# A change to a kernel

A Trainium2 kernel in Tile. Each change is traced through the code before it is run; then its result is given, and at the end why.

## The inputs

From the reference program:

~~~python
kernel_name = 'mk_prb_d1_jaxref_r4_2cd30c'
def setup_inputs(seed: int=0):
    np.random.seed(seed)
    _w = jnp.asarray
    def _L0_attn_setup():
        import jax, jax.numpy as jnp
        import numpy as np
        NUM_HEADS = 16
        HIDDEN = 256
        HEAD_DIM = HIDDEN // NUM_HEADS
        B, L = (1, 512)
        key = jax.random.key(seed)
        ks = jax.random.split(key, 5)
        scale = 1.0 / np.sqrt(HIDDEN)
        x = jax.random.normal(ks[0], (B, L, HIDDEN), dtype=jnp.float32)
        Wq = jax.random.normal(ks[1], (HIDDEN, HIDDEN), dtype=jnp.float32) * scale
        Wk = jax.random.normal(ks[2], (HIDDEN, HIDDEN), dtype=jnp.float32) * scale
        Wv = jax.random.normal(ks[3], (HIDDEN, HIDDEN), dtype=jnp.float32) * scale
        Wo = jax.random.normal(ks[4], (HIDDEN, HIDDEN), dtype=jnp.float32) * scale
        return {'x': x, 'Wq': Wq, 'Wk': Wk, 'Wv': Wv, 'Wo': Wo}
    _L0_attn_in = _L0_attn_setup()
    def _L0_ffn_setup():
        import jax, jax.numpy as jnp
        import numpy as np
        B, S, H, I, E, TOP_K = (1, 512, 256, 512, 8, 2)
        key = jax.random.key(seed)
        ks = jax.random.split(key, 6)
        x = jax.random.normal(ks[0], (B, S, H), dtype=jnp.float32)
        Wr = jax.random.normal(ks[1], (H, E), dtype=jnp.float32) * (1.0 / np.sqrt(H))
        br = jnp.zeros((E,), dtype=jnp.float32)
        W1 = jax.random.normal(ks[2], (E, H, I), dtype=jnp.float32) * (1.0 / np.sqrt(H))
        W3 = jax.random.normal(ks[3], (E, H, I), dtype=jnp.float32) * (1.0 / np.sqrt(H))
        W2 = jax.random.normal(ks[4], (E, I, H), dtype=jnp.float32) * (1.0 / np.sqrt(I))
        return {'x': x, 'Wr': Wr, 'br': br, 'W1': W1, 'W3': W3, 'W2': W2}
    _L0_ffn_in = _L0_ffn_setup()
    _d = {'L0_attn_x': _L0_attn_in['x'], 'L0_attn_Wq': _L0_attn_in['Wq'], 'L0_attn_Wk': _L0_attn_in['Wk'], 'L0_attn_Wv': _L0_attn_in['Wv'], 'L0_attn_Wo': _L0_attn_in['Wo'], 'L0_ffn_Wr': _L0_ffn_in['Wr'], 'L0_ffn_br': _L0_ffn_in['br'], 'L0_ffn_W1': _L0_ffn_in['W1'], 'L0_ffn_W3': _L0_ffn_in['W3'], 'L0_ffn_W2': _L0_ffn_in['W2']}
    _x0 = _d['L0_attn_x']
    _d['L0_attn_x'] = jax.random.normal(jax.random.fold_in(jax.random.key(seed), 1), (8, 1024, 256), dtype=_x0.dtype)
    del _x0
    return _d
~~~

## The kernel

This version passes the check below. Parts that the changes do not touch are left out, as marked.

~~~python
from contextlib import ExitStack
import concourse.bass as bass
import concourse.tile as tile
from concourse import mybir
from concourse._compat import with_exitstack
from concourse.masks import make_identity
F32 = mybir.dt.float32
I32 = mybir.dt.int32
AF = mybir.ActivationFunctionType
ALU = mybir.AluOpType
AX = mybir.AxisListType
P = 128
HEADS = 16
HD = 16
HALF = P // HD
PAIR = 2 * HD
EPS_NORM = 1e-5
EPS_DEN = 1e-6
@with_exitstack
def tile_attention_moe(
# ... lines 21 to 29 left out
    w1: bass.AP,
    w3: bass.AP,
    w2: bass.AP,
    out: bass.AP,
):
    nc = tc.nc
    B, L, H = x.shape
    E, _, I = w1.shape
    KC = H // P
    IC = I // P
    TB = 512
    NCH = TB // P
    N = B * L
    NBLK = N // TB
    BLK_PER_SEQ = L // TB
    NT = N // P
# ... lines 46 to 56 stand in the diff
    dram = ctx.enter_context(tc.tile_pool(name="dram", bufs=1, space=bass.MemoryType.DRAM))
    one = ctx.enter_context(tc.tile_pool(name="one", bufs=1))
    two = ctx.enter_context(tc.tile_pool(name="two", bufs=2))
    four = ctx.enter_context(tc.tile_pool(name="four", bufs=4))
    masked = ctx.enter_context(tc.tile_pool(name="masked", bufs=8))
# ... lines 62 to 82 stand in the diff
    wr_sb = const.tile([P, KC, E], F32, name="wr_sb")
    br_sb = const.tile([P, E], F32, name="br_sb")
    nc.scalar.dma_start(out=wr_sb, in_=wr.rearrange("(k p) e -> p k e", p=P))
    nc.scalar.dma_start(out=br_sb, in_=br.partition_broadcast(P))
    nc.scalar.dma_start(out=wq_sb, in_=wqT.rearrange("(k p) o -> p k o", p=P))
    nc.scalar.dma_start(out=wkv_sb[:, :, 0, :], in_=wkT.rearrange("(k p) o -> p k o", p=P))
    nc.scalar.dma_start(out=wkv_sb[:, :, 1, :], in_=wvT.rearrange("(k p) o -> p k o", p=P))
    nc.scalar.dma_start(out=wo_sb, in_=woT.rearrange("(k p) o -> p k o", p=P))
    ident = const.tile([P, P], F32, name="ident")
    make_identity(nc, ident)
    causal = const.tile([P, P], F32, name="causal")
    nc.gpsimd.memset(causal, 1.0)
    nc.gpsimd.affine_select(
        out=causal, in_=causal, pattern=[[1, P]], compare_op=ALU.is_ge,
        fill=0.0, base=0, channel_multiplier=-1,
    )
    before = const.tile([P, P], F32, name="before")
# ... lines 100 to 104 left out
    ones = const.tile([P, P], F32, name="ones")
    nc.gpsimd.memset(ones, 1.0)
    own = const.tile([P, HALF], F32, name="own")
    nc.gpsimd.memset(own, 1.0)
    nc.gpsimd.affine_select(
        out=own, in_=own, pattern=[[-HD, HALF]], compare_op=ALU.is_ge,
        fill=0.0, base=0, channel_multiplier=1,
    )
    nc.gpsimd.affine_select(
        out=own, in_=own, pattern=[[HD, HALF]], compare_op=ALU.is_ge,
        fill=0.0, base=HD - 1, channel_multiplier=-1,
    )
    def iota(name, n, step, base, mult):
        it = const.tile([P, n], F32, name=name)
        nc.gpsimd.iota(
            it, pattern=[[step, n]], base=base, channel_multiplier=mult,
# ... lines 121 to 127 stand in the diff
    for j in range(2):
        nc.gpsimd.iota(
            entry[:, bass.ts(j, NT), 0], pattern=[[P, NT]], base=1, channel_multiplier=1,
            allow_small_or_imprecise_dtypes=True,
        )
    count = f_one.tile([P, E, 1], F32, name="count")
    nc.gpsimd.iota(
        count[:, :, 0], pattern=[[N, E]], base=0, channel_multiplier=0,
        allow_small_or_imprecise_dtypes=True,
    )
    neg_half = const.tile([P, NCH], F32, name="neg_half")
    nc.gpsimd.memset(neg_half, -0.5)
    par = const.tile([P, 2], F32, name="par")
    nc.vector.tensor_reduce(
        par, own.rearrange("p (r a) -> p a r", a=2), op=ALU.add, axis=AX.X
    )
    heads = const.tile([P, P], F32, name="heads")
# ... lines 145 to 192 stand in the diff
                nc.tensor.transpose(
# ... lines 194 to 203 stand in the diff
                nc.tensor.matmul(
                    lg_ps[:, c, :], lhsT=xnT[:, k, bass.ts(c, P)], rhs=wr_sb[:, k, :],
                    start=(k == 0), stop=(k == KC - 1),
                )
        nc.vector.tensor_tensor(
# ... lines 209 to 219 stand in the diff
        tiles = slice(a * NCH, b * NCH)
        def work(name, *shape):
            return f_three.tile([P, *shape], F32, tag=f"w{len(shape)}", name=name)
        desc_b = desc.unsqueeze(1).to_broadcast([P, n, E])
        lg = lg_all[:, tiles, :]
        hits, best = [], []
        for j in range(2):
            best.append(f_two.tile([P, n], F32, tag=f"best{j}", name="best"))
            nc.vector.tensor_reduce(best[j], lg, op=ALU.max, axis=AX.X)
            same = work("same", n, E)
            nc.vector.tensor_tensor(
                same, lg, best[j].unsqueeze(2).to_broadcast([P, n, E]), ALU.is_equal
            )
            nc.vector.tensor_tensor(same, same, desc_b, ALU.mult)
            first = work("first", n)
            nc.vector.tensor_reduce(first, same, op=ALU.max, axis=AX.X)
            hits.append(f_two.tile([P, n, E], F32, tag=f"hit{j}", name="hit"))
            nc.vector.tensor_tensor(
                hits[j], desc_b, first.unsqueeze(2).to_broadcast([P, n, E]), ALU.is_equal
            )
            if j == 0:
                rest = work("rest", n, E)
# ... lines 242 to 255 left out
        tot = f_two.tile([P, E, n], F32, tag="tot", name="tot")
        nc.vector.tensor_copy(tot, cnt_ps[:, 1])
        pos = f_two.tile([P, E, n], F32, tag="pos", name="pos")
        reset = new[:, :, 0:n]
        if n < MOST:
            reset = f_one.tile([P, E, n], F32, tag="reset", name="reset")
            nc.vector.tensor_copy(reset, new[:, :, 0:n])
        nc.vector.tensor_tensor_scan(
            pos.rearrange("p e t -> p (e t)"), reset.rearrange("p e t -> p (e t)"),
            tot.rearrange("p e t -> p (e t)"), 0.0, ALU.mult, ALU.add,
        )
        nc.vector.tensor_tensor(tot, pos, tot, ALU.subtract)
        nc.vector.tensor_tensor(tot, tot, count.to_broadcast([P, E, n]), ALU.add)
        nc.vector.tensor_tensor(count, count, pos[:, :, n - 1 : n], ALU.add)
        nc.vector.tensor_tensor(pos, cnt_ps[:, 0], tot, ALU.add)
# ... lines 271 to 277 stand in the diff
        nc.vector.tensor_tensor(diff, best[1], best[0], ALU.subtract)
        nc.scalar.activation(diff, diff, AF.Exp)
        den2 = work("den2", n)
        nc.vector.tensor_scalar(den2, diff, 1.0, None, ALU.add)
        wt = work("wt", n)
        nc.vector.reciprocal(wt, den2)
        nc.vector.tensor_copy(entry[:, tiles, 1], wt)
# ... lines 285 to 291 stand in the diff
            i = j * NT + T
            nc.gpsimd.indirect_dma_start(
                out=maps_d[(2 * T + j) % MAPS][:, :],
                out_offset=bass.IndirectOffsetOnAxis(ap=slot_i[:, i : i + 1], axis=0),
                in_=entry[:, i, :], in_offset=None,
            )
        del unmapped[:n]
    def other_tokens():
        rank_ps = ps_y.tile([P, 2, E], F32, tag="y", name="rank_ps")
        nc.tensor.matmul(
            rank_ps.rearrange("p t e -> p (t e)"), lhsT=before,
            rhs=others.rearrange("p t e -> p (t e)"), start=True, stop=False,
            skip_group_check=True,
        )
        nc.tensor.matmul(
            rank_ps[:, 1, :], lhsT=ones, rhs=others[:, 0, :], start=False, stop=True,
            skip_group_check=True,
        )
        rank = f_one.tile([P, 2, E], F32, name="rank")
        nc.vector.tensor_copy(rank, rank_ps)
        other = f_one.tile([P, E], F32, name="other")
# ... lines 313 to 319 stand in the diff
                )
                nc.tensor.matmul(
                    num_ps[:, e : e + 1], lhsT=at, rhs=entry[:, T, 0:1],
                    start=(T == 0), stop=(T == 1),
# ... lines 324 to 416 stand in the diff
        nc.scalar.activation(neg[:, :n], neg[:, :n], AF.Exp, scale=-1.0)
        nc.vector.scalar_tensor_tensor(dst, z, 0.0, neg[:, :n], ALU.max, ALU.add)
    def own_v(va, c, a, b):
        pairs = va[:, c, a:b].rearrange("p g s d -> p g (s d)")
# ... lines 421 to 436 stand in the diff
            for k in range(KC):
                nc.tensor.matmul(
                    z, lhsT=wq_sb[:, k, bass.ts(o, P)], rhs=xnT[:, k, :],
                    start=(k == 0), stop=(k == KC - 1),
                )
            elu1(qT[:, o, :], z, TB)
            for a in range(2):
                nc.scalar.mul(qm[:, o, a, :], qT[:, o, :], par[:, a : a + 1])
            yield
        for c in range(NCH):
            z = ps_mm.tile([P, 2, H], F32, tag="mm", name="zkv")
            for k in range(KC):
                nc.tensor.matmul(
                    z.rearrange("p a h -> p (a h)"),
                    lhsT=xnT[:, k, bass.ts(c, P)],
# ... lines 452 to 460 left out
        fresh = t % BLK_PER_SEQ == 0
        qks = []
        for o in range(KC):
            tp = ps_t.tile([P, TB], F32, tag="t", name="tp")
# ... lines 465 to 485 left out
    def scores(t, c):
        qT, qm, kT, kn, va, rden = blocks[t]
        first = t % BLK_PER_SEQ == 0 and c == 0
        last = t % BLK_PER_SEQ == BLK_PER_SEQ - 1 and c == NCH - 1
        span = bass.ts(c, P)
        s_ps = [ps_mm.tile([P, KC, 2, P], F32, tag="mm", name="s_ps") for r in range(4)]
        for hh in range(KC):
            for r in range(4):
                rows = slice(32 * r, 32 * r + 32)
# ... lines 495 to 519 left out
    def weigh(t, c, s_sb, before_c):
        qT, qm, kT, kn, va, rden = blocks[t]
        first = t % BLK_PER_SEQ == 0 and c == 0
        span = bass.ts(c, P)
        o_ps = ps_t.tile([P, KC, P], F32, tag="t", name="o_ps")
        if not first:
            for hh in range(KC):
                nc.tensor.matmul(
                    o_ps[:, hh, :], lhsT=before_c[:, hh, :], rhs=qT[:, hh, span],
                    start=(hh == 0), stop=False, skip_group_check=True,
                )
        for hh in range(KC):
            for a in range(2):
                for r in range(4):
                    nc.tensor.matmul(
                        o_ps[32 * r : 32 * r + 32, hh, :],
                        lhsT=va[:, c, 4 * hh + r, a, :],
                        rhs=s_sb[r][:, 2 * hh + a, :],
                        start=(first and a == 0), stop=(a == 1), skip_group_check=True,
                    )
        oT = two.tile([P, KC, P], F32, tag="oT", name="oT")
        nc.vector.scalar_tensor_tensor(
            oT, rden[:, :, span], 1.0 / EPS_DEN, o_ps, ALU.min, ALU.mult
# ... lines 543 to 594 stand in the diff
        waiting = scores(t, 0)
        yield
        for c in range(NCH):
# ... lines 598 to 640 stand in the diff
        for k in range(KC):
# ... lines 642 to 658 stand in the diff
        for s in range(2):
            ps = ps_mm.tile([P, IC, P], F32, tag="mm", name="gu_ps")
            for i in range(IC):
                for k in range(KC):
                    nc.tensor.matmul(
                        ps[:, i, :], lhsT=w13[:, s, k, bass.ts(i, P)], rhs=xgT[j][:, k, :],
# ... lines 665 to 694 stand in the diff
            ffn_weights(j + 2)
        if j < NF:
            ffn_hidden(j)
        if j + 1 < NF:
# ... lines 699 to 739 stand in the diff
    import concourse.bacc as _bacc
    import concourse.tile as _tile
    from concourse import mybir as _mybir
    from concourse.bass_utils import run_bass_kernel_spmd as _run
    given = {
        "x": inputs["L0_attn_x"],
        "wqT": _np.asarray(inputs["L0_attn_Wq"]).T,
        "wkT": _np.asarray(inputs["L0_attn_Wk"]).T,
        "wvT": _np.asarray(inputs["L0_attn_Wv"]).T,
        "woT": _np.asarray(inputs["L0_attn_Wo"]).T,
# ... lines 750 to 753 left out
        "w2": inputs["L0_ffn_W2"],
# ... lines 755 to 757 left out
    for name, a in given.items():
        a = _np.ascontiguousarray(a)
        arrays[f"in_{name}_dram"] = a
        args.append(nc.dram_tensor(f"in_{name}_dram", a.shape, _mybir.dt.from_np(a.dtype), kind="ExternalInput").ap())
    shape, dtype = _OUT
    args.append(nc.dram_tensor("out_0_dram", shape, _mybir.dt.from_np(_np.dtype(dtype)), kind="ExternalOutput").ap())
# ... lines 764 to 767 left out
~~~

## The check

Each version is built for the chip and then run in the instruction-level simulator with its race detector on. The run must end, and the outputs must be finite and agree with the reference within bounds. A version can fail by a data race, a semaphore race, a deadlock, NaN or inf, wrong values, a read of memory that it has not written, or a refusal by the build. The simulator fills memory that was never written with NaN and refuses most reads of bytes that still belong to an earlier tile. Tile gives a tile its slot at its first write; tiles of one tag take their slots in the order in which the code first writes them, while other ready work may be reordered; a deadlock over slots is found when the kernel is built. The race detector takes semaphore waits and drains, with what follows from them, as order. Queue order serves between TensorE's matmuls and transposes, except in the row-tile case below; on another engine it does not order a compute instruction's write after an earlier compute instruction's read, whatever the distance. It also counts as data races, when nothing orders them, two engines on one PSUM bank and 32-partition quadrant, reads included; two matmuls from different row tiles of one tiling mode into one bank and quadrant; and two Pool instructions in which different Q7 cores both read or both write the same 16 partitions, the cores being counted from each operand's start partition. A wait on an engine's compute instruction covers its earlier compute instructions. Most reads of SBUF or PSUM bytes last written under another tensor's name are refused, padding included.

## Change 1, to the kernel above

~~~diff
--- before.py
+++ after.py
@@ -46,11 +46,15 @@
     NS = 2 * NT
     assert NS == P
     NF = NS + E - 1
-    NFP = NF + 1
+    FB = 4
+    FT = FB * NCH
+    N1 = (2 * FT * P - E * (P - 1) + P - 1) // P
+    N2 = NF - N1
+    assert N2 <= P
     MAPS = 4
     ROWS = N // P
-    MROWS = (E - 1) * ROWS + NFP
-    ROUNDS = {1: 0, 4: 2, 7: 5, 10: 8, 13: 11, 15: 14}
+    MROWS = E * ROWS + P
+    ROUND = 2
     xf = x.flatten_outer_dims().rearrange("(t c p) h -> t p c h", p=P, c=NCH)
     of = out.flatten_outer_dims().rearrange("(t c p) h -> t p c h", p=P, c=NCH)
     const = ctx.enter_context(tc.tile_pool(name="const", bufs=1))
@@ -62,21 +66,33 @@
     ps_mm = ctx.enter_context(tc.tile_pool(name="ps_mm", bufs=4, space=bass.MemoryType.PSUM))
     ps_y = ctx.enter_context(tc.tile_pool(name="ps_y", bufs=2, space=bass.MemoryType.PSUM))
     ps_t = ctx.enter_context(tc.tile_pool(name="ps_t", bufs=2, space=bass.MemoryType.PSUM))
-    front = ctx.enter_context(ExitStack())
-    f_one = front.enter_context(tc.tile_pool(name="f_one", bufs=1))
-    f_two = front.enter_context(tc.tile_pool(name="f_two", bufs=2))
-    f_three = front.enter_context(tc.tile_pool(name="f_three", bufs=3))
-    f_four = front.enter_context(tc.tile_pool(name="f_four", bufs=4))
+    f_one = ctx.enter_context(tc.tile_pool(name="f_one", bufs=1))
+    f_two = ctx.enter_context(tc.tile_pool(name="f_two", bufs=2))
+    f_three = ctx.enter_context(tc.tile_pool(name="f_three", bufs=3))
+    f_x = ctx.enter_context(tc.tile_pool(name="f_x", bufs=3))
+    early = ctx.enter_context(ExitStack())
+    e_one = early.enter_context(tc.tile_pool(name="e_one", bufs=1))
+    e_two = early.enter_context(tc.tile_pool(name="e_two", bufs=2))
+    xn1_d = dram.tile([FT * P, H], F32, name="xn1_d")
     xn_d = dram.tile([N, H], F32, name="xn_d")
     xnT_d = dram.tile([NBLK, P, KC * TB], F32, name="xnT_d")
     maps_d = [dram.tile([MROWS * P, 2], F32, name=f"map{i}_d") for i in range(MAPS)]
+    xn1_f = xn1_d.rearrange("(t c p) h -> t p c h", p=P, c=NCH)
     xn_f = xn_d.rearrange("(t c p) h -> t p c h", p=P, c=NCH)
     out_rows = out.flatten_outer_dims()
+    xbs = {}
+    for t in range(FB):
+        xbs[t] = e_one.tile([P, NCH, H], F32, name=f"xb{t}")
+        nc.sync.dma_start(out=xbs[t], in_=xf[t])
     def load_x(t):
-        xb = f_four.tile([P, NCH, H], F32, tag="xb", name=f"xb{t}")
-        nc.sync.dma_start(out=xb, in_=xf[t])
-        return xb
-    xbs = {t: load_x(t) for t in range(3)}
+        xbs[t] = f_x.tile([P, NCH, H], F32, tag="xb", name=f"xb{t}")
+        nc.scalar.dma_start(out=xbs[t], in_=xf[t])
+    w2_sb = const.tile([P, E * IC * H], F32, name="w2_sb")
+    w2_v = w2_sb.rearrange("p (e c h) -> p e c h", e=E, c=IC)
+    for e in range(E):
+        last_w2 = nc.sync.dma_start(
+            out=w2_v[:, e], in_=w2[e].rearrange("(c p) h -> p c h", p=P)
+        )
     wq_sb = const.tile([P, KC, H], F32, name="wq_sb")
     wkv_sb = const.tile([P, KC, 2, H], F32, name="wkv_sb")
     wo_sb = const.tile([P, KC, H], F32, name="wo_sb")
@@ -121,7 +137,7 @@
             allow_small_or_imprecise_dtypes=True,
         )
         return it
-    cols = iota("cols", NFP, 1, 0, 0)
+    cols = iota("cols", P, 1, 0, 0)
     desc = iota("desc", E, -1, E, 0)
     row = iota("row", 1, 0, 0, 1)
     entry = const.tile([P, NS, 2], F32, name="entry")
@@ -145,48 +161,65 @@
     nc.vector.tensor_copy(
         heads.rearrange("p (h d) -> p h d", d=HD), own.unsqueeze(2).to_broadcast([P, HALF, HD])
     )
-    vas = []
-    for pool in (const, f_one):
-        vas.append(pool.tile([P, NCH, HALF, 2, PAIR], F32, name="va"))
-        nc.gpsimd.memset(vas[-1], 0.0)
-    blank = f_one.tile([P, MROWS * 2], F32, name="blank")
-    nc.vector.memset(blank, 0.0)
-    for i in range(MAPS):
-        nc.sync.dma_start(out=maps_d[i].rearrange("(p s) w -> p (s w)", p=P), in_=blank)
+    va = const.tile([P, NCH, HALF, 2, PAIR], F32, name="va")
+    nc.gpsimd.memset(va, 0.0)
+    blank = f_one.tile([P, MROWS // 2], F32, name="blank")
+    nc.gpsimd.memset(blank, 0.0)
     causal_b = causal.unsqueeze(1).to_broadcast([P, 4, P])
     heads_b = heads.unsqueeze(1).to_broadcast([P, KC, P])
     lg_all = f_one.tile([P, NT, E], F32, name="lg_all")
-    def moments(t):
-        xb = xbs[t]
-        st = f_three.tile([P, NCH, 6], F32, tag="st", name="st")
-        mv = f_three.tile([P, NCH, 2], F32, tag="mv", name="mv")
-        for c in range(NCH):
-            nc.vector.bn_stats(st[:, c, :], xb[:, c, :])
-            nc.vector.bn_aggr(mv[:, c, :], st[:, c, :])
-        ve = f_three.tile([P, NCH], F32, tag="ve", name="ve")
-        nc.vector.tensor_scalar(ve, mv[:, :, 1], EPS_NORM, None, ALU.add)
-        less = f_three.tile([P, NCH], F32, tag="less", name="less")
-        nc.vector.tensor_scalar(less, mv[:, :, 0], -1.0, None, ALU.mult)
-        rstd = f_three.tile([P, NCH], F32, tag="rstd", name="rstd")
-        nc.gpsimd.tensor_tensor(rstd, ve, neg_half, ALU.pow)
-        norms[t] = mv, less, rstd
     norms = {}
     turned = {}
+    def moments(t, n):
+        def small(name, *shape, dtype=F32):
+            return f_two.tile([P, n * NCH, *shape], dtype, tag=name, name=name)
+        st = small("st", 6)
+        mv = small("mv", 2)
+        for c in range(n * NCH):
+            nc.vector.bn_stats(st[:, c, :], xbs[t + c // NCH][:, c % NCH, :])
+            nc.vector.bn_aggr(mv[:, c, :], st[:, c, :])
+        v = small("v")
+        nc.vector.tensor_scalar(v, mv[:, :, 1], EPS_NORM, None, ALU.add)
+        if t < FB:
+            y = small("y0")
+            nc.gpsimd.tensor_tensor(y, v, neg_half, ALU.pow)
+        else:
+            half = small("half")
+            nc.vector.tensor_scalar(half, v, -0.5, None, ALU.mult)
+            bits = small("bits", dtype=I32)
+            nc.vector.tensor_scalar(bits, v.bitcast(I32), 1, None, ALU.arith_shift_right)
+            nc.vector.tensor_scalar(bits, bits, -1.0, float(0x5F3759DF), ALU.mult, ALU.add)
+            y = bits.bitcast(F32)
+            for i in range(4):
+                sq = small("sq")
+                nc.vector.tensor_tensor(sq, y, y, ALU.mult)
+                nc.vector.tensor_tensor(sq, sq, half, ALU.mult)
+                y_new = small(f"y{i % 2}")
+                nc.vector.scalar_tensor_tensor(y_new, sq, 1.5, y, ALU.add, ALU.mult)
+                y = y_new
+        less = small("less")
+        nc.vector.scalar_tensor_tensor(less, mv[:, :, 0], -1.0, y, ALU.mult, ALU.mult)
+        for i in range(n):
+            norms[t + i] = less[:, bass.ts(i, NCH)], y[:, bass.ts(i, NCH)]
     def normalise(t):
         xb = xbs.pop(t)
-        mv, less, rstd = norms.pop(t)
-        xn = f_three.tile([P, NCH, H], F32, tag="xn", name="xn")
+        less, rstd = norms.pop(t)
+        xn = f_two.tile([P, NCH, H], F32, tag="xn", name="xn")
         for c in range(NCH):
-            if c % 2:
-                nc.scalar.add(xn[:, c, :], xb[:, c, :], less[:, c : c + 1])
-                nc.scalar.mul(xn[:, c, :], xn[:, c, :], rstd[:, c : c + 1])
+            if t < FB and c % 2 == 0:
+                nc.vector.tensor_scalar(
+                    xn[:, c, :], xb[:, c, :], rstd[:, c : c + 1], less[:, c : c + 1],
+                    ALU.mult, ALU.add,
+                )
             else:
-                nc.vector.tensor_scalar(
-                    xn[:, c, :], xb[:, c, :], mv[:, c, 0:1], rstd[:, c : c + 1],
-                    ALU.subtract, ALU.mult,
-                )
-        nc.sync.dma_start(out=xn_f[t], in_=xn)
-        xnT = f_three.tile([P, KC, TB], F32, tag="xnT", name="xnT")
+                nc.scalar.activation(
+                    xn[:, c, :], xb[:, c, :], AF.Identity, bias=less[:, c : c + 1],
+                    scale=rstd[:, c : c + 1],
+                )
+        if t < FB:
+            nc.scalar.dma_start(out=xn1_f[t], in_=xn)
+        nc.scalar.dma_start(out=xn_f[t], in_=xn)
+        xnT = (two if t == 0 else f_two).tile([P, KC, TB], F32, tag="xnT", name="xnT")
         for k in range(KC):
             tp = ps_t.tile([P, TB], F32, tag="t", name="tp")
             for c in range(NCH):
@@ -194,10 +227,11 @@
                     tp[:, bass.ts(c, P)], xn[:, c, bass.ts(k, P)], ident
                 )
             nc.scalar.copy(xnT[:, k, :], tp)
-        nc.scalar.dma_start(out=xnT_d[t], in_=xnT.rearrange("p k l -> p (k l)"))
+        if t > 0:
+            nc.scalar.dma_start(out=xnT_d[t], in_=xnT.rearrange("p k l -> p (k l)"))
         turned[t] = xnT
     def logits(t):
-        xnT = turned.pop(t)
+        xnT = turned[t]
         lg_ps = ps_y.tile([P, NCH, E], F32, tag="y", name="lg_ps")
         for c in range(NCH):
             for k in range(KC):
@@ -209,11 +243,12 @@
             lg_all[:, bass.ts(t, NCH), :], lg_ps,
             br_sb.unsqueeze(1).to_broadcast([P, NCH, E]), ALU.add,
         )
-    MOST = 3 * NCH
+    MOST = FT
     new = f_one.tile([P, E, MOST], F32, name="new")
     nc.gpsimd.memset(new, 1.0)
     nc.gpsimd.memset(new[:, :, 0:1], 0.0)
     slot_i = f_one.tile([P, NS], I32, name="slot_i")
+    slot_f = e_one.tile([P, 2, FT], F32, name="slot_f")
     others = f_one.tile([P, 2, E], F32, name="others")
     def route(a, b):
         n = (b - a) * NCH
@@ -271,7 +306,7 @@
         for j in range(2):
             mine = work("mine", n, E)
             nc.vector.tensor_tensor(mine, pos.rearrange("p e t -> p t e"), hits[j], ALU.mult)
-            slot = work("slot", n)
+            slot = slot_f[:, j, :] if a == 0 else work("slot", n)
             nc.vector.tensor_reduce(slot, mine, op=ALU.add, axis=AX.X)
             nc.vector.tensor_copy(slot_i[:, j * NT + a * NCH : j * NT + b * NCH], slot)
         diff = work("diff", n)
@@ -285,7 +320,9 @@
         nc.vector.tensor_tensor(
             entry[:, NT + a * NCH : NT + b * NCH, 1], diff, wt, ALU.mult
         )
-        unmapped.extend((T, j) for T in range(a * NCH, b * NCH) for j in range(2))
+        for T in range(a * NCH, b * NCH):
+            turned.pop(T // NCH, None)
+            unmapped.extend((T, j) for j in range(2))
     unmapped = []
     def to_maps(n):
         for T, j in unmapped[:n]:
@@ -313,7 +350,7 @@
         num_ps = ps_y.tile([P, E], F32, tag="y", name="num_ps")
         for e in range(E):
             for T in range(2):
-                at = f_three.tile([P, P], F32, tag="at", name="at")
+                at = f_two.tile([P, P], F32, tag="at", name="at")
                 nc.vector.tensor_scalar(
                     at, cols[:, 0:P], rank[:, T, e : e + 1], others[:, T, e : e + 1],
                     ALU.is_equal, ALU.mult,
@@ -324,93 +361,152 @@
                 )
         nc.vector.tensor_copy(other, num_ps)
         return other
-    def sizes():
-        rows_i = f_one.tile([P, E], I32, name="rows_i")
-        size = f_one.tile([P, E], F32, name="size")
+    def sizes(up):
+        rows_i = f_two.tile([P, E], I32, tag="rows_i", name="rows_i")
+        size = f_two.tile([P, E], F32, tag="size", name="size")
         nc.vector.tensor_scalar(size, desc, float(N), float(-E * N), ALU.mult, ALU.add)
         nc.vector.tensor_tensor(size, count[:, :, 0], size, ALU.add)
-        nc.vector.tensor_scalar(rows_i, size, float(P - 1), None, ALU.add)
+        nc.vector.tensor_scalar(rows_i, size, float(P - 1 if up else 0), None, ALU.add)
         nc.vector.tensor_scalar(rows_i, rows_i, 7, None, ALU.arith_shift_right)
-        rows = f_one.tile([P, E], F32, name="rows")
+        rows = f_two.tile([P, E], F32, tag="rows", name="rows")
         nc.vector.tensor_copy(rows, rows_i)
-        upto = f_one.tile([P, E], F32, name="upto")
+        return rows
+    def add_up(rows, name):
+        upto = f_one.tile([P, E], F32, name=name)
         nc.vector.tensor_tensor_scan(
             upto, ones[:, 0:1].to_broadcast([P, E]), rows, 0.0, ALU.mult, ALU.add
         )
-        room = f_one.tile([P, E], F32, name="room")
-        nc.vector.tensor_scalar(room, rows, -1.0, float(ROWS), ALU.mult, ALU.add)
-        where_i = []
-        for i in range(2):
-            j_at = f_one.tile([P, 1], F32, name="j_at")
-            nc.vector.tensor_scalar(j_at, row, float(i * P), None, ALU.add)
-            done = f_one.tile([P, E - 1], F32, name="done")
-            nc.vector.tensor_scalar(
-                done, upto[:, 0 : E - 1], j_at[:, 0:1], None, ALU.is_le
-            )
-            nc.vector.tensor_tensor(done, done, room[:, 0 : E - 1], ALU.mult)
-            where = f_one.tile([P, 1], F32, name="where")
-            nc.vector.tensor_reduce(where, done, op=ALU.add, axis=AX.X)
-            where_i.append(const.tile([P, 1], I32, name=f"where{i}"))
-            nc.vector.tensor_tensor(where_i[i], where, j_at, ALU.add)
-        past = f_one.tile([P, NFP, E - 1], F32, name="past")
+        return upto
+    def experts_of(upto, n, pool, tag, name):
+        past = pool.tile([P, n, E - 1], F32, tag=tag, name="past")
         nc.vector.tensor_tensor(
-            past, cols.unsqueeze(2).to_broadcast([P, NFP, E - 1]),
-            upto[:, 0 : E - 1].unsqueeze(1).to_broadcast([P, NFP, E - 1]), ALU.is_ge,
-        )
-        te = f_one.tile([P, NFP], F32, name="te")
+            past, cols[:, 0:n].unsqueeze(2).to_broadcast([P, n, E - 1]),
+            upto[:, 0 : E - 1].unsqueeze(1).to_broadcast([P, n, E - 1]), ALU.is_ge,
+        )
+        te = f_one.tile([P, n], F32, name=f"te{name}")
         nc.vector.tensor_reduce(te, past, op=ALU.add, axis=AX.X)
-        te_i = const.tile([P, NFP], I32, name="te_i")
-        nc.vector.tensor_copy(te_i[0:1, :], te[0:1, :])
+        te_i = const.tile([1, n], I32, name=f"te_i{name}")
+        nc.vector.tensor_copy(te_i, te[0:1, :])
+        return past, te, te_i
+    def first_batch():
+        upto = add_up(sizes(False), "upto1")
+        nc.vector.tensor_scalar(upto, upto, float(N1), None, ALU.min)
+        taken = f_one.tile([P, E], F32, name="taken")
+        nc.vector.tensor_copy(taken[:, 0:1], upto[:, 0:1])
+        nc.vector.tensor_tensor(taken[:, 1:E], upto[:, 1:E], upto[:, 0 : E - 1], ALU.subtract)
+        past, _, te_i = experts_of(upto, N1, e_one, "past", "1")
+        room = e_one.tile([P, E], F32, name="room1")
+        nc.vector.tensor_scalar(room, taken, -1.0, float(ROWS), ALU.mult, ALU.add)
+        nc.vector.tensor_tensor(
+            past, past, room[:, 0 : E - 1].unsqueeze(1).to_broadcast([P, N1, E - 1]), ALU.mult
+        )
+        where = e_one.tile([P, N1], F32, name="where1")
+        nc.vector.tensor_reduce(where, past, op=ALU.add, axis=AX.X)
+        nc.vector.tensor_tensor(where, where, cols[:, 0:N1], ALU.add)
+        row_i = e_one.tile([P, 2, FT], I32, name="row_i")
+        nc.vector.tensor_scalar(
+            row_i, slot_i.rearrange("p (j t) -> p j t", j=2)[:, :, 0:FT], 7, None,
+            ALU.arith_shift_right,
+        )
+        row_f = e_one.tile([P, 2, FT], F32, name="row_f")
+        nc.vector.tensor_copy(row_f, row_i)
+        place = e_one.tile([P, 2, FT], F32, name="place")
+        nc.vector.scalar_tensor_tensor(
+            place.rearrange("p j t -> p (j t)"), row_f.rearrange("p j t -> p (j t)"), float(-P),
+            slot_f.rearrange("p j t -> p (j t)"), ALU.mult, ALU.add,
+        )
+        ps = ps_y.tile([P, 2, N1], F32, tag="y", name="first_ps")
+        part = FT // 2
+        for j in range(2):
+            for a in (0, part):
+                span = slice(a, a + part)
+                at = e_two.tile([P, part, P], F32, tag="at_place", name="at_place")
+                nc.vector.tensor_tensor(
+                    at, cols.unsqueeze(1).to_broadcast([P, part, P]),
+                    place[:, j, span].unsqueeze(2).to_broadcast([P, part, P]), ALU.is_equal,
+                )
+                of_row = e_two.tile([P, part, N1], F32, tag="of_row", name="of_row")
+                nc.vector.tensor_tensor(
+                    of_row, where.unsqueeze(1).to_broadcast([P, part, N1]),
+                    row_f[:, j, span].unsqueeze(2).to_broadcast([P, part, N1]), ALU.is_equal,
+                )
+                held = e_two.tile([P, part, 2, N1], F32, tag="held", name="held")
+                for w in range(2):
+                    nc.vector.tensor_tensor(
+                        held[:, :, w, :], of_row,
+                        entry[:, j * NT + a : j * NT + a + part, w].unsqueeze(2)
+                        .to_broadcast([P, part, N1]), ALU.mult,
+                    )
+                for i in range(part):
+                    nc.tensor.matmul(
+                        ps.rearrange("p w n -> p (w n)"), lhsT=at[:, i, :],
+                        rhs=held[:, i].rearrange("p w n -> p (w n)"),
+                        start=(j == 0 and a == 0 and i == 0),
+                        stop=(j == 1 and a == part and i == part - 1),
+                    )
+        slots = const.tile([P, 2, N1], F32, name="slots1")
+        nc.vector.tensor_copy(slots, ps)
+        src_i = const.tile([P, N1], I32, name="src1_i")
+        nc.vector.tensor_scalar(src_i, slots[:, 0], -1.0, None, ALU.add)
+        return taken, (xn1_d, te_i, slots, src_i, src_i)
+    def second_batch(taken, other):
+        rows = sizes(True)
+        left = f_one.tile([P, E], F32, name="left")
+        nc.vector.tensor_tensor(left, rows, taken, ALU.subtract)
+        upto = add_up(left, "upto2")
+        _, te, te_i = experts_of(upto, N2, f_x, "xb", "2")
+        room = f_one.tile([P, E - 1], F32, name="room2")
+        nc.vector.tensor_scalar(
+            room, rows[:, 0 : E - 1], -1.0, float(ROWS), ALU.mult, ALU.add
+        )
+        nc.vector.tensor_tensor(room, room, taken[:, 1:E], ALU.add)
+        done = f_one.tile([P, E - 1], F32, name="done")
+        nc.vector.tensor_scalar(done, upto[:, 0 : E - 1], row[:, 0:1], None, ALU.is_le)
+        nc.vector.tensor_tensor(done, done, room, ALU.mult)
+        where = f_one.tile([P, 1], F32, name="where2")
+        nc.vector.tensor_reduce(where, done, op=ALU.add, axis=AX.X)
+        nc.vector.tensor_tensor(where, where, row, ALU.add)
+        where_i = f_one.tile([P, 1], I32, name="where_i")
+        nc.vector.tensor_tensor(where_i, where, taken[:, 0:1], ALU.add)
         short = f_one.tile([P, E], F32, name="short")
         nc.vector.tensor_scalar(short, rows, 1.5, None, ALU.is_lt)
         fill = f_one.tile([P, E], F32, name="fill")
         nc.vector.tensor_scalar(fill, other, -1.0, row[:, 0:1], ALU.add, ALU.subtract)
         nc.vector.tensor_tensor(fill, fill, short, ALU.mult)
         nc.vector.tensor_scalar(fill, fill, row[:, 0:1], 1.0, ALU.add, ALU.add)
-        fills = const.tile([P, NFP], F32, name="fills")
-        nc.vector.memset(fills, 0.0)
+        fills = f_one.tile([P, N2], F32, name="fills")
         for e in range(E):
-            mine = f_two.tile([P, NFP], F32, tag="mine", name="mine")
+            mine = f_two.tile([P, N2], F32, tag="mine", name="mine")
+            if e == 0:
+                mine = fills
             nc.vector.tensor_scalar(
                 mine, te, float(e), fill[:, e : e + 1], ALU.is_equal, ALU.mult
             )
-            nc.vector.tensor_tensor(fills, fills, mine, ALU.add)
-        return where_i, te_i, fills
-    def read_maps():
-        got = [
-            one.tile([n, MAPS, 2 * P], F32, tag=tag, name="got")
-            for n, tag in ((P, "qm"), (NFP - P, "kn"))
-        ]
-        for k in range(2):
-            n = (P, NFP - P)[k]
-            for i in range(MAPS):
-                nc.gpsimd.indirect_dma_start(
-                    out=got[k][:, i, :], out_offset=None,
-                    in_=maps_d[i].rearrange("(r p) w -> r (p w)", p=P),
-                    in_offset=bass.IndirectOffsetOnAxis(ap=where_i[k][0:n, :], axis=0),
-                )
-        tp = ps_t.tile([P, 2, NFP], F32, tag="t", name="map_t")
-        for k in range(2):
-            n = (P, NFP - P)[k]
-            for i in range(1, MAPS):
-                nc.vector.tensor_tensor(
-                    got[k][:, 0, :], got[k][:, 0, :], got[k][:, i, :], ALU.add
-                )
-            pair = got[k][:, 0, :].rearrange("r (p w) -> r p w", w=2)
-            for w in range(2):
-                nc.tensor.transpose(
-                    tp[:, w, k * P : k * P + n], pair[:, :, w], ident[0:n, 0:n]
-                )
-        slots = const.tile([P, 2, NFP], F32, name="slots")
+            if e > 0:
+                nc.vector.tensor_tensor(fills, fills, mine, ALU.add)
+        got = f_x.tile([N2, MAPS, 2 * P], F32, tag="xb", name="got")
+        for i in range(MAPS):
+            nc.gpsimd.indirect_dma_start(
+                out=got[:, i, :], out_offset=None,
+                in_=maps_d[i].rearrange("(r p) w -> r (p w)", p=P),
+                in_offset=bass.IndirectOffsetOnAxis(ap=where_i[0:N2, :], axis=0),
+            )
+        for i in range(1, MAPS):
+            nc.vector.tensor_tensor(got[:, 0, :], got[:, 0, :], got[:, i, :], ALU.add)
+        pair = got[:, 0, :].rearrange("r (p w) -> r p w", w=2)
+        tp = ps_t.tile([P, 2, N2], F32, tag="t", name="map_t")
+        for w in range(2):
+            nc.tensor.transpose(tp[:, w, :], pair[:, :, w], ident[0:N2, 0:N2])
+        slots = const.tile([P, 2, N2], F32, name="slots2")
         nc.vector.tensor_copy(slots, tp)
-        src_i = const.tile([P, NFP], I32, name="src_i")
+        src_i = const.tile([P, N2], I32, name="src2_i")
         nc.vector.tensor_scalar(src_i, slots[:, 0], -1.0, 0.0, ALU.add, ALU.max)
-        empty = one.tile([P, NFP], F32, tag="kT", name="empty")
+        empty = f_one.tile([P, N2], F32, name="empty")
         nc.vector.tensor_scalar(empty, slots[:, 0], 0.5, None, ALU.is_lt)
         nc.vector.tensor_tensor(empty, empty, fills, ALU.mult)
-        dst_i = const.tile([P, NFP], I32, name="dst_i")
+        dst_i = const.tile([P, N2], I32, name="dst2_i")
         nc.vector.scalar_tensor_tensor(dst_i, slots[:, 0], -1.0, empty, ALU.add, ALU.add)
-        return slots, src_i, dst_i
+        return xn_d, te_i, slots, src_i, dst_i
     def elu1(dst, z, n):
         neg = two.tile([P, TB], F32, tag="neg", name="neg")
         nc.scalar.activation(neg[:, :n], z, AF.Relu, scale=-1.0)
@@ -421,16 +517,17 @@
         return pairs.rearrange("p g (q d) -> p g q d", d=HD)[:, :, 0:4:3, :]
     sums = [None]
     blocks = {}
-    def project(t, which=0):
-        pool = (one, f_one)[which]
-        xnT = two.tile([P, KC, TB], F32, tag="xnT", name="xnT")
-        nc.sync.dma_start(out=xnT.rearrange("p k l -> p (k l)"), in_=xnT_d[t])
-        qT = pool.tile([P, KC, TB], F32, tag="qT", name="qT")
-        qm = pool.tile([P, KC, 2, TB], F32, tag="qm", name="qm")
-        kn = pool.tile([P, NCH, H], F32, tag="kn", name="kn")
-        kT = pool.tile([P, KC, TB], F32, tag="kT", name="kT")
-        rden = pool.tile([P, KC, TB], F32, tag="rden", name="rden")
-        va = vas[which]
+    def project(t):
+        if t == 0:
+            xnT = turned[0]
+        else:
+            xnT = two.tile([P, KC, TB], F32, tag="xnT", name="xnT")
+            nc.sync.dma_start(out=xnT.rearrange("p k l -> p (k l)"), in_=xnT_d[t])
+        qT = one.tile([P, KC, TB], F32, tag="qT", name="qT")
+        qm = one.tile([P, KC, 2, TB], F32, tag="qm", name="qm")
+        kn = one.tile([P, NCH, H], F32, tag="kn", name="kn")
+        kT = one.tile([P, KC, TB], F32, tag="kT", name="kT")
+        rden = one.tile([P, KC, TB], F32, tag="rden", name="rden")
         blocks[t] = qT, qm, kT, kn, va, rden
         for o in range(KC):
             z = ps_mm.tile([P, TB], F32, tag="mm", name="zq")
@@ -543,52 +640,21 @@
         )
         return oT
     ats = {}
-    def attend(t, c, oT, fresh):
+    def attend(t, c, oT):
         if c == 0:
-            ats[t] = two.tile([P, NCH, H], F32, tag="at", name=f"at{t}")
-            if fresh:
-                nc.sync.dma_start(out=ats[t], in_=xf[t])
+            ats[t] = one.tile([P, NCH, H], F32, tag="at", name=f"at{t}")
         a_ps = ps_y.tile([P, H], F32, tag="y", name="a_ps")
         for hh in range(2):
-            ins = nc.tensor.matmul(
+            nc.tensor.matmul(
                 a_ps, lhsT=oT[:, hh, :], rhs=wo_sb[:, hh, :],
                 start=(hh == 0), stop=(hh == 1),
             )
         at = ats[t]
-        if fresh:
-            last_add[0] = nc.vector.tensor_tensor(at[:, c, :], a_ps, at[:, c, :], ALU.add)
-        else:
-            nc.scalar.copy(at[:, c, :], a_ps)
-        last_ps[0] = ins
+        nc.scalar.copy(at[:, c, :], a_ps)
         if c == NCH - 1:
-            if fresh:
-                nc.sync.dma_start(out=of[t], in_=at)
-            else:
-                nc.gpsimd.dma_start(out=of[t], in_=at, accum_op=ALU.add)
+            nc.gpsimd.dma_start(out=of[t], in_=at, accum_op=ALU.add)
             del ats[t], blocks[t]
-    last_add, last_ps = [None], [None]
-    def paired_blocks(n):
-        yield from project(0)
-        waiting = scores(0, 0)
-        for t in range(n):
-            following = project(t + 1, (t + 1) % 2) if t + 1 < n else iter(())
-            for c in range(NCH):
-                if c + 1 < NCH:
-                    coming = scores(t, c + 1)
-                elif t + 1 < n:
-                    coming = scores(t + 1, 0)
-                else:
-                    coming = None
-                yield
-                oT = weigh(*waiting)
-                yield
-                for _ in range((4, 3, 3, 1)[c]):
-                    if next(following, 0) is None:
-                        yield
-                attend(t, c, oT, True)
-                yield
-                waiting = coming
-    def block_steps(t, fresh):
+    def block_steps(t):
         for i, _ in enumerate(project(t)):
             if i in (1, 3, 5, 7):
                 yield
@@ -598,43 +664,53 @@
             coming = scores(t, c + 1) if c + 1 < NCH else None
             oT = weigh(*waiting)
             yield
-            attend(t, c, oT, fresh)
+            attend(t, c, oT)
             if c in (0, 2):
                 yield
             waiting = coming
-    FB = 4
-    FIRST = 5
-    pieces = paired_blocks(FB)
-    moments(0)
-    moments(1)
-    for t in range(NBLK):
-        if t + 3 < NBLK:
-            xbs[t + 3] = load_x(t + 3)
-        if t + 2 < NBLK:
-            moments(t + 2)
-        to_maps(9)
+    STEPS = 11
+    steps_made = [0]
+    def attention():
+        for t in range(NBLK):
+            yield from block_steps(t)
+    steps = attention()
+    def attend_upto(n):
+        while steps_made[0] < min(n, NBLK * STEPS):
+            next(steps)
+            steps_made[0] += 1
+        if steps_made[0] == NBLK * STEPS:
+            next(steps, None)
+    for t in range(FB):
+        moments(t, 1)
+    for t in range(FB):
         normalise(t)
-        for u in (t - 1, t) if t == NBLK - 1 else (t - 1,):
-            if u >= 0:
-                logits(u)
-            if u in ROUNDS:
-                route(ROUNDS[u], u + 1)
-        if t >= 4:
-            next(pieces)
-            next(pieces)
-        if t == 5:
-            other = other_tokens()
-    to_maps(NS)
-    where_i, te_i, fills = sizes()
+    for t in range(FB, FB + 3):
+        load_x(t)
+    for t in range(FB):
+        logits(t)
+    attend_upto(2)
+    route(0, FB)
+    taken, first = first_batch()
+    attend_upto(4)
+    early.close()
+    ffn2 = ctx.enter_context(tc.tile_pool(name="ffn2", bufs=2))
+    ffn3 = ctx.enter_context(tc.tile_pool(name="ffn3", bufs=3))
+    ffn4 = ctx.enter_context(tc.tile_pool(name="ffn4", bufs=4))
+    ffn8 = ctx.enter_context(tc.tile_pool(name="ffn8", bufs=8))
+    batches = [first, None]
     xg = {}
     xgT = {}
     ws = {}
     hs = {}
+    ys = {}
+    def of_tile(j):
+        return (*batches[0], j) if j < N1 else (*batches[1], j - N1)
     def ffn_load(j):
+        rows, _, _, src_i, _, i = of_tile(j)
         xg[j] = ffn4.tile([P, H], F32, tag="xg", name="xg")
         nc.gpsimd.indirect_dma_start(
-            out=xg[j], out_offset=None, in_=xn_d[:, :],
-            in_offset=bass.IndirectOffsetOnAxis(ap=src_i[:, j : j + 1], axis=0),
+            out=xg[j], out_offset=None, in_=rows[:, :],
+            in_offset=bass.IndirectOffsetOnAxis(ap=src_i[:, i : i + 1], axis=0),
         )
     def ffn_turn(j):
         tp = ps_t.tile([P, KC, P], F32, tag="t", name="xg_t")
@@ -642,17 +718,21 @@
             nc.tensor.transpose(tp[:, k, :], xg.get(j)[:, bass.ts(k, P)], ident)
         xgT[j] = ffn2.tile([P, KC, P], F32, tag="xgT", name="xgT")
         nc.scalar.copy(xgT[j], tp)
+    def expert_of(j, engine):
+        _, te_i, _, _, _, i = of_tile(j)
+        return nc.values_load(
+            te_i[0:1, i : i + 1], engines=[engine], min_val=0, max_val=E - 1,
+            skip_runtime_bounds_check_because="a count of E - 1 comparisons",
+        )
     def ffn_weights(j):
-        e = nc.values_load(
-            te_i[0:1, j : j + 1], engines=[mybir.EngineType.SP], min_val=0, max_val=E - 1,
-            skip_runtime_bounds_check_because="a count of E - 1 comparisons",
-        )
+        e = expert_of(j, mybir.EngineType.SP)
         ws[j] = ffn3.tile([P, 2, KC, I], F32, tag="w13", name="w13")
         for s, w in enumerate((w1, w3)):
-            nc.sync.dma_start(
+            ins = nc.sync.dma_start(
                 out=ws[j][:, s],
                 in_=w[bass.ds(e, 1)].rearrange("a (k p) i -> p (a k) i", p=P),
             )
+        return ins
     def ffn_hidden(j):
         w13 = ws.pop(j)
         gu = []
@@ -665,30 +745,31 @@
                         start=(k == 0), stop=(k == KC - 1),
                     )
             gu.append(ps)
-        hT = ffn3.tile([P, IC, P], F32, tag="hT", name="hT")
+        hT = ffn2.tile([P, IC, P], F32, tag="hT", name="hT")
         nc.scalar.activation(hT, gu[0], AF.Silu)
         nc.vector.tensor_tensor(hT, gu[1], hT, ALU.mult)
         hs[j] = hT
     def ffn_out(j):
+        _, _, slots, _, _, k = of_tile(j)
         hT = hs.pop(j)
-        e = nc.values_load(
-            te_i[0:1, j : j + 1], engines=[mybir.EngineType.PE], min_val=0, max_val=E - 1,
-            skip_runtime_bounds_check_because="a count of E - 1 comparisons",
-        )
+        e = expert_of(j, mybir.EngineType.PE)
         y_ps = ps_y.tile([P, H], F32, tag="y", name="y_ps")
         for i in range(IC):
             nc.tensor.matmul(
                 y_ps, lhsT=hT[:, i, :], rhs=w2_sb[:, bass.ds(e * (IC * H) + i * H, H)],
                 start=(i == 0), stop=(i == IC - 1),
             )
-        y = ffn3.tile([P, H], F32, tag="y", name="y")
-        nc.vector.tensor_scalar(y, y_ps, slots[:, 1, j : j + 1], None, ALU.mult)
+        ys[j] = ffn8.tile([P, H], F32, tag="y", name="y")
+        nc.vector.tensor_scalar(ys[j], y_ps, slots[:, 1, k : k + 1], None, ALU.mult)
+    def ffn_store(j):
+        _, _, _, _, dst_i, i = of_tile(j)
         nc.gpsimd.indirect_dma_start(
             out=out_rows,
-            out_offset=bass.IndirectOffsetOnAxis(ap=dst_i[:, j : j + 1], axis=0),
-            in_=y, in_offset=None, compute_op=ALU.add,
-        )
-    def ffn_step(j):
+            out_offset=bass.IndirectOffsetOnAxis(ap=dst_i[:, i : i + 1], axis=0),
+            in_=ys.pop(j), in_offset=None, compute_op=ALU.add,
+        )
+    stored = [0]
+    def ffn_step(j, behind):
         if j + 3 < NF:
             ffn_load(j + 3)
         if j + 2 < NF:
@@ -699,41 +780,52 @@
             ffn_turn(j + 1)
         if j > 0:
             ffn_out(j - 1)
-    for _ in pieces:
-        pass
-    front.close()
-    ffn2 = ctx.enter_context(tc.tile_pool(name="ffn2", bufs=2))
-    ffn3 = ctx.enter_context(tc.tile_pool(name="ffn3", bufs=3))
-    ffn4 = ctx.enter_context(tc.tile_pool(name="ffn4", bufs=4))
-    experts = ctx.enter_context(tc.tile_pool(name="experts", bufs=1))
-    w2_sb = experts.tile([P, E * IC * H], F32, name="w2_sb")
-    w2_v = w2_sb.rearrange("p (e c h) -> p e c h", e=E, c=IC)
-    for e in range(E):
-        nc.sync.dma_start(out=w2_v[:, e], in_=w2[e].rearrange("(c p) h -> p c h", p=P))
-    for t in range(FB, FIRST):
-        for _ in block_steps(t, True):
-            pass
-    for t in range(FIRST, NBLK):
-        nc.sync.dma_start(out=of[t], in_=xf[t])
-    with tc.issue_after(last_add[0].ins), tc.issue_after(last_ps[0].ins):
-        slots, src_i, dst_i = read_maps()
+        for _ in range(2):
+            if stored[0] < j - behind:
+                ffn_store(stored[0])
+                stored[0] += 1
     for j in range(3):
         ffn_load(j)
     for j in range(2):
-        ffn_weights(j)
-    STEPS = 11
-    made = 0
-    total = (NBLK - FIRST) * STEPS
-    n = 0
-    for t in range(FIRST, NBLK):
-        for _ in block_steps(t, False):
-            n += 1
-            while made < NF and made < n * NF / total:
-                if made == 0:
-                    ffn_turn(0)
-                ffn_step(made)
-                made += 1
-    ffn_step(NF)
+        last_w = ffn_weights(j)
+    for i in range(MAPS):
+        with tc.issue_after(last_w.ins):
+            nc.sync.dma_start(
+                out=maps_d[i].rearrange("(p a s) w -> p a (s w)", p=P, a=4),
+                in_=blank.unsqueeze(1).to_broadcast([P, 4, MROWS // 2]),
+            )
+    ffn_turn(0)
+    LATE = 6
+    READ = 19
+    AHEAD = 3 + 12
+    for j in range(NF + 1):
+        t = FB + j
+        if t < NBLK:
+            if j % 2 == 0:
+                moments(t, 2)
+            normalise(t)
+            if t + 3 < NBLK:
+                load_x(t + 3)
+            logits(t)
+            if (j + 1) % ROUND == 0:
+                route(t + 1 - ROUND, t + 1)
+            if j == 0:
+                other = other_tokens()
+        to_maps(8)
+        if j == READ:
+            batches[1] = second_batch(taken, other)
+        if j < READ:
+            attend_upto(4 + j * (AHEAD - 4) // READ)
+        else:
+            attend_upto(AHEAD + (NBLK * STEPS - AHEAD) * (j - READ + 1) // (NF - READ - 3))
+        ffn_step(j, LATE if j < N1 else 0)
+        if j < 4:
+            for i in range(4):
+                with tc.issue_after(last_w.ins):
+                    nc.sync.dma_start(out=of[4 * j + i], in_=xf[4 * j + i])
+    while stored[0] < NF:
+        ffn_store(stored[0])
+        stored[0] += 1
 _OUT = ((8, 1024, 256), "float32")
 def kernel(**inputs):
     import numpy as _np
~~~

### Trace

1. Hunks in order.
 - Constants: `FB`, `FT`, `N1`, `N2`, `MROWS`, `ROUND`.
 - Pools: `f_x`, `e_one`, `e_two` and `xn1_d` are new; `w2_sb` moves to `const`; loads of x change queue.
 - `cols` shrinks to P; there is one `va`, and `blank` is smaller.
 - `moments` takes `n` blocks and uses a Newton root; `normalise` has new arithmetic, stores and an xnT pool.
 - `logits` keeps `turned`; `route` pops it and writes `slot_f`.
 - `sizes` is split into `add_up`, `experts_of`, `first_batch`, `second_batch`.
 - `project` uses `turned[0]`; `attend` only accumulates; the paired path goes.
 - FFN tiles come from two batches; stores are delayed by `ffn_store`; the main loop is rewritten.

2. Constants. NT=64, NS=128, NF=135, FT=16. `N1` = (4096-1016+127)//128 = 25 and N2=110, so `N2 <= P` holds. Does block 0..3 always give 25 full rows? Eight experts lose at most 127 entries each, so at least 3080 entries lie in full rows, and ceil(3080/128)=25. At most 135 rows exist, so at most 110 remain.

3. Early slots. `moments(t, 1)` runs for t=0..3 while `less` and `y0` have two slots. Does moments(2) wait for ever? Its first write of `y0` needs the release of y0(0), whose last reader is normalise(0). That needs xb0, `less`(0), y0(0), `xn`, `ps_t` and `ident`, none behind moments(2). Ready work may move ahead, so the slot frees; moments(3) follows normalise(1) alike.

4. `xnT`: t=0 sits in `two`, t=1,2,3 in `f_two` with two slots. The copy of normalise(3) needs turned[1] free, and its readers are the `xnT_d` store and logits(1). logits(1) uses `ps_y`, while the blocked copies hold only `ps_t`. lg_ps(0) is evacuated by VectorE from `br_sb`, loaded earlier. No cycle forms. `turned.pop` comes in route, after logits and after project(0) has bound `turned[0]`.

5. Newton values. `half` is -0.5v, `sq` becomes -0.5·v·y², and `(sq + 1.5) * y` is the proper step. The seed `0x5F3759DF - (bits >> 1)` goes through fp32, losing only tens of units in the last place, which four steps remove. `y` ends in `y1` (i=3); `norms` serves t and t+1, both normalised before the next moments. `less` = -mean·rstd, and both paths give x·rstd+less.

6. x loads: 4,5,6 before the loop; load_x(7) at j=0 follows normalise(4), so three slots suffice. moments(14,2) at j=10 needs xb 15, loaded at j=8.

7. First batch. `sizes(False)`: desc·N-E·N is -e·N, so `size` is the count and the shift floors it. `upto` is clipped at 25; `where` = col + Σ(64-taken) gives 64e plus the local row. `row_f` is slot>>7, `place` is slot-128·row; `slot_f` is fully written for both j by route(0,4). The 2·2·8=32 matmuls start only at j=a=i=0 and stop at the last, into [P,2,25], 200 bytes of one bank. A taken row has all 128 places, so `src_i` is in 0..2047, inside `xn1_d`, written by normalise(0..3). Destinations are unique within a tile, as the scatter-add rule of the Trainium skill's "DMA: Bandwidth & Descriptors" demands.

8. Closing `early`: `xb0..3`, `slot_f`, `past` and the place tiles have their last readers before `early.close()`. `taken` and te1 live in `f_one`; `slots1`, `src1_i` and `te_i1` in `const`. No later line names an early tile.

9. Maps. MROWS=640; 81920·2 elements = 128·4·320, matching `blank` [P,320] broadcast by 4. The zero stores precede every `to_maps` in the code. Routes feed 32 entries first, then 16 at odd j to j=11; with 8 mapped per j, all 128 are out by j=15, before READ=19.

10. Second batch. For expert k, `where` = row + taken_0 + Σ(64-rows_e+taken_{e+1}) = 64k + taken_k + (row-upto_{k-1}). The highest index stays below 640. `past` is 110·7·4=3080 bytes and `got` 4096, both within an `xb` slot. Is a `mine` read unwritten at e=0? There `mine = fills`, and the write initialises all of `fills`; the spare tile is never accessed. Empty places have zero weight, source 0 and destination the partition's own row or `other`; for a multi-row expert, tokens below 128 sit in its first row, so its last tile cannot repeat them. `others` comes from route lines partly left out; other_tokens runs after route(0,4), which covers tiles 0 and 1.

11. FFN loop. `batches[1]` is set at j=19; its first use is ffn_load(25) at j=22. `ys` has 8 slots: at j=7 seven exist and one is stored; at j=25, y 18..24 are seven and two leave. From then `stored < j` never passes ys[j-1]. hT needs two slots, w13 three, xg four.

12. Output. `of[4*j+i]` is filled for all 16 blocks at j=0..3. Block 0's accumulate comes only after step 11, which needs j≥13; the first ffn_store is at j=7. Both follow the fill in the code, and the tracking of accesses to `out` orders them. The `issue_after` edges point to the weights of tile 1, already traced, which await nothing later.

13. Attention. Steps per block are 4+1+4+2=11. project(1) begins at step 12, j=14, and `xnT_d[1]` was stored long before. At j=131 the target is 15+161·113/113=176, and `next(steps, None)` runs the last attend.

14. Space after `early` closes. `const` is about 56,200 bytes, `one` 28,672, the printed part of `two` 14,336, `f_one` about 6,600, the printed part of `f_two` about 23,800, `f_x` 12,288, `ffn*` 43,008 (w13 24,576; xgT and hT 6,144; xg 4,096; y 8,192). `masked` and `four` have their tiles in lines left out, so the total cannot be formed. With 2 KiB per `masked` slot the pools listed and `masked` come to about 201,300 of about 212,800, without `four` and the tiles in lines left out ("SBUF — State Buffer" gives about 208 KiB usable). The build could still refuse here.

15. Operands. The Pool compute instructions added are memsets and a pow starting at partition 0 in SBUF. Transposes use `ident[0:N2, 0:N2]` with 110 input partitions, legal and under one bank. AF.Identity takes [P,1] bias and scale.

16. Weighing: no fault was found in the printed lines. The riskiest new access is the gather from `xn1_d` by `src1_i`; it is closed by the full-row bound in `N1` and by `nc.scalar.dma_start(out=xn1_f[t], in_=xn)`. What remains is space and the early slot order. The forecast is a pass.

Verdict before the run: it passes the check (chance of passing: 75 in 100).

### Result

The version passed the check.

## Why change 1 passed

A near version deadlocked:

~~~text
DeadlockException: Deadlock detected!
Tile reset_1243 (needed by I-1244, InstTensorCopy from kernel.py::296) is waiting for a slot of tag 'reset' (without tag= or offset=, a tile's tag is its name) of pool 'f_one' (bufs=1); all of that tag's slots are held by reset_899.
Tile wt_455 (needed by I-456, InstReciprocal from kernel.py::317) is waiting for a slot of tag 'w1' of pool 'f_two' (bufs=2); all of that tag's slots are held by den2_453, diff_450.
Tile xnT_4502 (needed by I-4503, InstDMACopy from kernel.py::524) is waiting for a slot of tag 'xnT' (without tag= or offset=, a tile's tag is its name) of pool 'two' (bufs=2); all of that tag's slots are held by xnT_2920, xnT_3805.
[cut]
~~~

From that version to this one:

~~~diff
--- before.py
+++ after.py
@@ -69,4 +69,5 @@
     f_one = ctx.enter_context(tc.tile_pool(name="f_one", bufs=1))
     f_two = ctx.enter_context(tc.tile_pool(name="f_two", bufs=2))
+    f_three = ctx.enter_context(tc.tile_pool(name="f_three", bufs=3))
     f_x = ctx.enter_context(tc.tile_pool(name="f_x", bufs=3))
     early = ctx.enter_context(ExitStack())
@@ -254,5 +255,5 @@
         tiles = slice(a * NCH, b * NCH)
         def work(name, *shape):
-            return f_two.tile([P, *shape], F32, tag=f"w{len(shape)}", name=name)
+            return f_three.tile([P, *shape], F32, tag=f"w{len(shape)}", name=name)
         desc_b = desc.unsqueeze(1).to_broadcast([P, n, E])
         lg = lg_all[:, tiles, :]
@@ -678,4 +679,6 @@
             next(steps)
             steps_made[0] += 1
+        if steps_made[0] == NBLK * STEPS:
+            next(steps, None)
     for t in range(FB):
         moments(t, 1)
~~~

The tightest place is the end of `route`. `diff`, `den2` and `wt` are all one-axis `work` tiles, so they share the tag `w1`. `nc.vector.reciprocal(wt, den2)` writes `wt` while it reads `den2`, and `diff` must live on for the later `diff, wt, ALU.mult` into `entry`. Three slots are therefore live at one instruction. `return f_three.tile(...)` with `bufs=3` supplies exactly three.

The near version drew `work` from `f_two`. Its message names the pair: `wt_455`, needed by an InstReciprocal, waits on `w1` of `f_two` (bufs=2), held by `den2_453` and `diff_450`. `den2` is released only after the reciprocal, and `diff` only after a product that needs `wt`, so no order frees a slot. That follows from the code and the message: a tile takes its slot at its first write and keeps it until its last access.

The entries for `reset_1243` and `xnT_4502` are likely stalls behind this one, as `wt_455` is the earliest of the three. The passing kernel before the change already used `f_three` in `work`; for `work` the change only moves that pool's opening line from `front` to `ctx`. The added `next(steps, None)` is a separate matter, bearing on the last `attend`, and the deadlock does not show its effect.

On a chip. No chip run of this version is shown, and a pass in the simulator leaves that open.

The trace in hindsight. The pass rests mainly on steps 3, 4, 7, 9, 10 and 11, whose slot counts, row formulas and loop trips recount correctly with one exception (25 and 110 rows, 640 map rows, seven live y tiles against eight slots). The exception is in step 11: `xg` needs three slots, not four, because `ffn_turn(j)` stands one step before `ffn_load(j + 3)`, so the fourth slot is spare and does no harm. The gap is one of coverage: no step counts the `w1` tiles of `route`, where three slots are all in use and one fewer deadlocks. Step 13 does close the final `next(steps, None)`. Step 10 rests partly on left-out lines for `others`. Step 14 could not form its total, because the tiles of `masked` and `four` are in left-out lines, and its list omits `f_three`. The result settles that the build found space and that the early slot order of steps 3 and 4 does not deadlock.

To carry over. When pools are regrouped or their `bufs` change, count for each shared tag the tiles live at one instruction, including its own output and any earlier tile whose later reader needs that output. A helper such as `work`, which makes its tag from the number of axes, puts tiles with different names on the same slots.
